# A change to a kernel

A Trainium2 kernel in raw Bass. Each change is traced through the code before it is run; then its result is given, and at the end why.

## The inputs

The reference program's inputs, by name, type and shape:

~~~text
x: float32 [6250, 256]
src: int32 [100000]
dst: int32 [100000]
L0_gnn_W: float32 [256, 256]
L0_gnn_bias: float32 [256]
L0_mix_Wqkv: float32 [256, 768]
L0_mix_Wproj: float32 [256, 256]
L0_mix_bproj: float32 [256]
L0_mix_ln_g: float32 [256]
L0_mix_ln_b: float32 [256]
L0_mix_Wg1: float32 [256, 64]
L0_mix_bg1: float32 [64]
L0_mix_Wg2: float32 [64, 256]
L0_mix_bg2: float32 [256]
L0_ffn_attention_mask: float32 [8, 1, 1, 512]
L0_ffn_wr: float32 [256, 1]
L0_ffn_br: float32 [1]
L0_ffn_w1: float32 [256, 1024]
L0_ffn_b1: float32 [1024]
L0_ffn_w2: float32 [1024, 256]
L0_ffn_b2: float32 [256]
~~~

## The kernel

This version passes the check below. Parts that the changes do not touch are left out, as marked.

~~~python
import itertools
import struct
from contextlib import ExitStack, contextmanager
import concourse.bass as bass
from concourse import mybir
F32 = mybir.dt.float32
BF16 = mybir.dt.bfloat16
F16 = mybir.dt.float16
I32 = mybir.dt.int32
ALU = mybir.AluOpType
ACT = mybir.ActivationFunctionType
AX = mybir.AxisListType
NODES, C, EDGES = 6250, 256, 100000
P = 125
NW = NODES // P
NPAIR = NW // 2
# ... lines 17 to 22 left out
HID = 4 * C
HC = HID // 128
KEEP = NODES // 2 - 1
# ... lines 26 to 29 left out
NB = 34
# ... lines 31 to 38 left out
PAD_ROW = NODES + 3 * NW - 1
LAG = 8
NXR = 4
DUE_MAX = 32000
# ... lines 43 to 55 left out
OWN_PARTS = 3
# ... lines 57 to 64 left out
RING = ROUND - 1
OWN = 98, 170, 242, 314, 386
NOWN = len(OWN)
OWN_FROM = FREED_ALONE + 2
OWN_UNTIL = 3
COPY_AHEAD = 2
# ... lines 71 to 77 stand in the diff
KEYS_AT = 42
SELF_AT = 44
DOWN_BY = 2
FIRST_LANES = (NB + LANES - 1) // LANES
USED_LANES = (NBLK * GROUP + LANES - 1) // LANES
MAINS_FIRST = (4, 16)
# ... lines 84 to 86 left out
EARLY = 768
KT_BANK = (4, 5)
EARLY_LOG = 8
SPRAY = 112
SPILL = 4
# ... lines 92 to 97 stand in the diff
            return ctx.enter_context(nc.sbuf_tensor(name, shape, dt))
        def sem(name):
            return ctx.enter_context(nc.semaphore(name))
        bank = [ctx.enter_context(nc.psum_tensor(f"bank{i}", [128, 512], F32)) for i in range(8)]
        big_t = sb("big_t", [128, NW, C])
        big_g = sb("big_g", [128, NW, C])
        xnT = big_t[:, :, 0:2 * P].rearrange("p w (c n) -> p w c n", c=2)
# ... lines 105 to 113 left out
        qkv = gath[:, NB - 6:NB, :].rearrange("p s c -> p (s c)").bitcast(F32).rearrange("p (c n) -> p c n", c=2)
# ... lines 115 to 133 left out
        ident = sb("ident", [128, 128])
# ... lines 135 to 137 left out
        ones = sb("ones", [128, 256])
# ... lines 139 to 148 left out
        Wqc = sb("Wqc", [128, 2, C])
        diag = WqT[:, :, :].rearrange("p a c -> p (a c)").rearrange("p (u n) -> p u n", u=4)
        proj = sb("proj", [128, 2, C])
# ... lines 152 to 154 left out
        w1_sb = sb("w1_sb", [128, 2, HID])
# ... lines 156 to 186 left out
        parts = sb("parts", [P, OWN_PARTS, 2, C], F16)
        gate_tmp = sb("gate_tmp", [128, NBLK])
        hg = gate_tmp[0:P, 2 * P:2 * P + 2 * GH].rearrange("p (j n) -> p j n", j=2)
        due_row = gate_tmp[0:1, :].bitcast(I32)
        own_rows = Wg2_b[0:NOWN, :].bitcast(I32)
# ... lines 192 to 201 stand in the diff
        vv_all = sb("vv", [128, 2, C + 2])
        x_n = vv_all[0:P, :, :]
# ... lines 204 to 209 stand in the diff
        ctxn = lnb_wide
        marks = lnb_wide[0:P, 0, 0:(1 << COARSE) - 1]
        reached_i = lnb_wide[0:P, 1, 0:(1 << COARSE) - 1].bitcast(I32)
        reached = lnb_wide[0:P, 1, 0:32].bitcast(BF16)[:, 0:(1 << COARSE) - 1]
        xt = h_s
# ... lines 215 to 224 left out
        zT = vv_all[:, :, :].rearrange("p a n -> p (a n)")[:, 0:2 * P].rearrange("p (c n) -> p c n", c=2)
# ... lines 226 to 237 left out
        eqsum = sb("eqsum", [P, 1])
        thr = sb("thr", [P, 2])
        want = sb("want", [P, 2])
        tmp1 = nwt[:, 0, 0:LEVELS]
        above = nwt[:, 1, 0:LEVELS + 1]
# ... lines 243 to 249 stand in the diff
        s_xr = [sem(f"s_xr{j}") for j in range(NXR)]
# ... lines 251 to 256 stand in the diff
        block = ctx.enter_context(nc.Block())
        src_v, dst_v = (of[0:EP * EW].rearrange("(p j) -> p j", p=EP) for of in (src, dst))
        src_s, dst_s = (of[EP * EW:EDGES].rearrange("(p a) -> p a", a=1) for of in (src, dst))
        held = [of[:, :, :].rearrange("p a c -> p (a c)") for of in (w1_sb, w2_sb)]
        held_at = (NW * HCH // 2 + 63) // 64 * 64
# ... lines 262 to 267 left out
        def turned_x(m, ahead=1):
            n = ahead * 2 * P
            if m < HELD:
                flat = held[m // 8][:, m % 8 * 2 * P:m % 8 * 2 * P + n]
                return flat.rearrange("p (w c n) -> p w c n", w=ahead, c=2)
# ... lines 273 to 278 stand in the diff
        hands = [(c, lo, hi) for c in range(1, GROUPS) for lo, hi in ((0, EP - c * LANES), (EP - c * LANES, EP))]
        def at_head(eng, first, end):
            return nc.Fori(first, end, engines=(eng.engine,), head_slot={eng.engine: 0})
        @contextmanager
        def counted(eng, name, first, end):
# ... lines 284 to 292 left out
        @block.sync
        def _(sp):
# ... lines 295 to 299 left out
            sp.wait_ge(s["pads"], 2)
            for to, of in ((e_int, src_s), (col_of, dst_s)):
                sp.dma_start(to[0:EP:EP // (GROUPS * SPARE), EW:EW + 1], of).then_inc(s["edges"], 16)
            for q in range(NXL):
                for lo, hi in halves:
# ... lines 305 to 311 stand in the diff
                (br_bc[:, :], br.rearrange("(a n) -> a n", a=1).to_broadcast([P, 1])),
            ]
            for to, of in late:
                sp.dma_start(to, of).then_inc(s["wload"], 16)
            with nc.allow_non_contiguous_dma(reason="a short vector onto partitions"):
                sp.dma_start(b1_sb[:, :], b1.rearrange("(c p) -> p c", p=128)).then_inc(s["wload"], 16)
            sp.wait_ge(s["hist"], NHIST + 1)
            sp.wait_ge(s["xstore"], HELD)
# ... lines 320 to 328 stand in the diff
                sp.dma_start(dealt_keys[to:to + hi - lo, c * HAND:(c + 1) * HAND],
                             ranked_keys[lo:hi, c * HAND:(c + 1) * HAND]).then_inc(s["dealt"], 16)
            def table_rows(m):
                n = m % NPARTS
                sp.wait_ge(s["split"], m + 1)
                for lo, hi in row_parts:
# ... lines 335 to 346 stand in the diff
            with nc.allow_non_contiguous_dma(reason="row numbers of one block, two from each partition"):
                for k in range(NOWN):
                    q = OWN[k]
                    sp.dma_start(own_rows[k:k + 1, :].rearrange("a (p u) -> a p u", u=GROUP),
                                 col_of[:, q * GROUP:(q + 1) * GROUP]).then_inc(s["turned"], 16)
            rows = [sp.alloc_register(f"own_row{n}") for n in range(AT_ONCE)]
            def gather_own(k, lo, hi):
                for n in range(lo, hi):
                    if n % AT_ONCE == 0:
                        sp.load(rows, own_rows[k:k + 1, n:n + AT_ONCE])
                    row = sp.snap(rows[n % AT_ONCE], min_val=0, max_val=NODES - 1)
                    sp.dma_start(gath[n // GROUP:n // GROUP + 1, RING * GROUP + n % GROUP, :],
                                 table[bass.ds(row, 1), :]).then_inc(s["own"], 16)
            freed, given = RING, 0
            for q in range(NBLK):
# ... lines 362 to 367 left out
                sp.sem_inc(s["arrived"], 1)
                free = RING + q + 1 - LAG
                if freed < free and freed < NBLK and (q < FREED_ALONE or q % FREED_BY == 0):
                    due = sp.value_load(due_row[0:1, q:q + 1], min_val=1, max_val=DUE_MAX)
                    sp.wait_ge(s["visits"], due)
                    sp.sem_inc(s["freed"], free - freed)
                    freed = free
                if k < NOWN:
                    first = OWN[k - 1] + 1 if k else OWN_FROM
                    end = OWN[k] + 1 - OWN_UNTIL
                    if q == OWN_FROM:
                        sp.wait_ge(s["vdone"], 1)
# ... lines 380 to 384 left out
                    if is_own(q + COPY_AHEAD):
                        to = (q + COPY_AHEAD) % RING
                        sp.wait_ge(s["own"], 16 * GEDGE * (k + 1))
                        assert freed > q + COPY_AHEAD
# ... lines 389 to 394 left out
        @block.gpsimd
        def _(g):
            g.iota(iota_i[:, :], pattern=[[1, 128]], base=0, channel_multiplier=0).then_inc(s["const"], 1)
            g.iota(part_i[:, :], pattern=[[0, 1]], base=0, channel_multiplier=1).then_inc(s["const"], 1)
            g.memset(ident[:, :], 0.0).then_inc(s["const"], 1)
            g.memset(ones[:, :], 1.0).then_inc(s["const"], 1)
            g.memset(zeros[:, :], 0.0).then_inc(s["const"], 1)
            g.memset(vv_all[:, :, C:C + 1], 1.0).then_inc(s["const"], 1)
            g.wait_ge(s["const"], 6)
            g.affine_select(out=ident[:, :], in_=ident[:, :], compare_op=ALU.not_equal, fill=1.0, base=0,
                            pattern=[[-1, 128]], channel_multiplier=1).then_inc(s["const2"], 1)
            g.affine_select(out=lower[:, :], in_=ones[:, 0:128], compare_op=ALU.is_gt, fill=0.0, base=0,
                            pattern=[[1, 128]], channel_multiplier=-1).then_inc(s["const2"], 1)
            g.affine_select(out=heads[:, :], in_=ones[:, 0:128], compare_op=ALU.is_ge, fill=0.0, base=0,
                            pattern=[[-32, 4], [0, 32]], channel_multiplier=1).then_inc(s["const2"], 1)
            g.wait_ge(s["const2"], 3)
# ... lines 411 to 417 stand in the diff
                g.tensor_scalar(diag[:, 2 + o, :], ident[:, :], b_col[:, o:o + 1], None, ALU.mult).then_inc(s["diag"], 1)
            done = [0]
            def step(ins):
                done[0] += 1
                ins.then_inc(s["roots"], 1)
                g.wait_ge(s["roots"], done[0])
# ... lines 424 to 432 left out
            g.sem_inc(s["stats"], 1)
# ... lines 434 to 436 left out
            g.sem_inc(s["ratio"], 1)
            g.wait_ge(s["guess"], 2)
            refined(r2[:, :], nwt[:, 0, :], nwt[:, 1, :])
            g.sem_inc(s["stats"], 1)
# ... lines 441 to 447 left out
            for q in range(NBLK):
                if q * GROUP == FIRST_LANES * LANES:
                    g.wait_ge(s["tabs"], 2)
                if q == ROUND - 6 // GROUP:
                    g.wait_ge(s["vdone"], 1)
                if is_own(q):
                    continue
                g.wait_ge(s["freed"], q + 1)
# ... lines 456 to 460 left out
        @block.scalar
        def _(a):
            for n, free in (("zT", 1), ("gelu", 1)):
                a.sem_inc(s[n], free)
            first = [
                (W_in[:, :, :], W.rearrange("(o p) i -> p o i", p=128)),
                (qkv[:, :, :], Wqkv.rearrange("(c p) n -> p c n", p=128)),
# ... lines 468 to 501 left out
            a.activation(WT[:, :, :], bank[0][:, :].rearrange("p (c n) -> p c n", c=2), ACT.Copy).then_inc(s["wev"], 1)
            a.activation(WqT[:, :, :], bank[1][:, :].rearrange("p (c n) -> p c n", c=2), ACT.Copy).then_inc(s["wev"], 1)
# ... lines 504 to 509 left out
            def stored(m):
                a.wait_ge(s["tp"], m + 1)
                if m == HELD:
                    a.wait_ge(s["hist"], NHIST + 1)
                a.activation(turned_x(m)[:, 0, :, :], bank[m % 2][:, 0:2 * P].rearrange("p (c n) -> p c n", c=2),
                             ACT.Copy).then_inc(s["xstore"], 1)
# ... lines 516 to 518 left out
                a.activation(hg[:, j, :], bank[2][0:P, 0:GH], ACT.Identity,
                             scale=r2[:, m:m + 1]).then_inc(s["hgv"], 1)
            def activated(m):
                a.wait_ge(s["gtp"], m + 1)
                a.activation(hgT[0:GH, m % 2, :], bank[7][0:GH, 0:P], ACT.Gelu, bias=bg1_t[:, :]).then_inc(s["ghT"], 1)
# ... lines 524 to 529 stand in the diff
            a.wait_ge(s["bg1"], 1)
            a.wait_ge(s["stats"], 2)
            for m in range(NW):
                if m + 1 < NW:
                    stored(m + 1)
                if m:
                    activated(m - 1)
# ... lines 537 to 542 stand in the diff
            gate_out(NW - 1)
            def h_out(m):
                j = m % 2
                n = m % NPARTS
                a.wait_ge(s["main"], m + 1)
                if m >= 2:
                    a.wait_ge(s["split"], m - 1)
                if m >= NPARTS:
                    a.wait_ge(s_tab[n], tab_landed(m, n))
                a.activation(h_s[:, j, :], bank[j][0:P, 0:C], ACT.Identity, scale=norm[:, m:m + 1])
                a.activation(part_of(n)[:, 0, :], bank[j][0:P, 0:C], ACT.Identity,
                             scale=norm[:, m:m + 1]).then_inc(s["hev"], 1)
            def exponents(m):
                j = m % 2
                a.wait_ge(s_xr[m % NXR], m // NXR * 16 + 16)
                if m >= 2:
                    a.wait_ge(s["ctxp"], m - 1)
                a.activation(x_n[:, j, 0:C], x_raw[:, m % NXR, :], ACT.Identity, bias=nmr[:, m:m + 1],
                             scale=rstd[:, m:m + 1]).then_inc(s["xnr"], 1)
                a.wait_ge(s["kv"], m + 1)
                a.activation(ek[:, j, :], bank[4 + j][0:P, 0:C], ACT.Exp).then_inc(s["ekv"], 1)
# ... lines 564 to 568 left out
            def x_rows(m):
                if m >= NXR:
                    a.wait_ge(s["xnr"], m - NXR + 1)
                a.dma_start(x_raw[:, m % NXR, :], x_v[:, m, :]).then_inc(s_xr[m % NXR], 16)
            a.wait_ge(s["moved"], 16 * (HELD // 8))
# ... lines 574 to 589 stand in the diff
                    if n < NW:
                        h_out(n)
                if m == SELF_AT:
                    for n in range(NPARTS):
                        a.wait_ge(s_tab[n], tab_landed(NW, n))
                    loads(0, 0)
            a.wait_ge(s["ctxp"], NW)
            for half in range(2):
                a.activation(key_sums[:, half, :], bank[6 + half][:, 0:C], ACT.Copy).then_inc(s["sumcp"], 1)
            a.wait_ge(s["sumtp"], 1)
            a.activation(key_sums_t[:, :, :], bank[4][:, :].rearrange("p (c n) -> p c n", c=2), ACT.Copy).then_inc(s["sumtc"], 1)
            def hidden(m):
                a.wait_ge(s["ztp"], m + 2)
                a.activation(zT[:, :, :], bank[4][:, 0:2 * P].rearrange("p (c n) -> p c n", c=2),
                             ACT.Copy).then_inc(s["zT"], 1)
# ... lines 605 to 610 left out
            def window(w, j, first=False, last=False):
                if not last:
                    loads(w + 1, 1 - j)
                a.wait_ge(s["sum"], w + 1)
                a.wait_ge(s["x1"], w + 1)
# ... lines 616 to 622 stand in the diff
                window(i * 2 + 1, 1)
                window(i * 2 + 2, 0)
            window(NW - 1, 1, last=True)
            hidden(NW - 1)
            for lo, hi in out_groups:
                a.wait_ge(s["final"], hi)
                a.dma_start(out_v[SPRAY:P, lo:hi, :], big_g[SPRAY:P, lo:hi, :]).then_inc(s["outs"], 16)
        @block.tensor
# ... lines 631 to 637 stand in the diff
                for u in range(HCH):
                    last = t.matmul(bank[3][:, 0:NW], hot_row[:, u // RUN, :, u % RUN], hot_win[:, u // RUN, :, u % RUN],
                                    start=False, stop=False, skip_group_check=True)
                last.then_inc(s["hist"], 1)
            histogram(0)
# ... lines 643 to 645 left out
            for o in range(2):
                t.matmul(bank[2][0:P, o * 128:(o + 1) * 128], ones[:, 0:P], diag[:, o, :], start=True, stop=True)
                t.matmul(bank[2][0:1, C + o * 128:C + (o + 1) * 128], ones[:, 0:1], diag[:, 2 + o, :], start=True, stop=True)
            for c in range(2):
                for o in range(2):
                    t.transpose(bank[0][:, c * C + o * 128:c * C + (o + 1) * 128],
                                W_in[:, o, c * 128:(c + 1) * 128], ident[:, :])
            for c in range(2):
                for o in range(2):
                    last = t.transpose(bank[1][:, c * C + o * 128:c * C + (o + 1) * 128],
                                       qkv[:, o, c * 128:(c + 1) * 128], ident[:, :])
# ... lines 657 to 661 left out
            def turn(m):
# ... lines 663 to 665 left out
                for c in range(2):
                    last = t.transpose(bank[m % 2][:, c * P:(c + 1) * P], xn[:, m % 2, c * 128:(c + 1) * 128], ident[0:P, 0:P])
                last.then_inc(s["tp"], 1)
            def hidden(m):
                t.wait_ge(s["xstore"], m + 1)
                if m:
                    t.wait_ge(s["hgv"], m)
                for c in range(2):
                    last = t.matmul(bank[2][0:P, 0:GH], turned_x(m)[:, 0, c, :], Wg1_g[:, c, :],
                                    start=c == 0, stop=c == 1)
# ... lines 676 to 687 stand in the diff
                if m:
                    t.wait_ge(s["ghT"], m)
                t.transpose(bank[7][0:GH, 0:P], hg[:, m % 2, :], ident[0:P, 0:P]).then_inc(s["gtp"], 1)
            def gate(m):
                t.wait_ge(s["ghT"], m + 1)
                if m:
                    t.wait_ge(s["gate"], m)
                for half in range(2):
                    last = t.matmul(bank[6][:, half * P:(half + 1) * P], Wg2_b[:, half * 128:(half + 1) * 128], hgT[:, m % 2, :],
# ... lines 697 to 716 left out
            def main(m):
                j = m % 2
                if m >= 2:
                    t.wait_ge(s["hev"], m - 1)
                for c in range(2):
                    t.matmul(bank[j][0:P, 0:C], xnT[:, m, c, :], WT[:, c, :], start=c == 0, stop=False)
                t.matmul(bank[j][0:P, 0:C], ones_b[0:65, 0:P], rows_h[:, :], start=False, stop=True).then_inc(s["main"], 1)
            def keys_of(m):
# ... lines 725 to 733 stand in the diff
                t.wait_ge(s["ekv"], m + 1)
                for half in range(2):
                    last = t.matmul(bank[6 + half][:, 0:C + 1], ek[:, j, half * 128:(half + 1) * 128], x_n[:, j, 0:C + 1],
                                    start=m == 0, stop=m == NW - 1, skip_group_check=True)
                last.then_inc(s["ctxp"], 1)
# ... lines 739 to 745 stand in the diff
                last = t.transpose(bank[3][0:1, C + half * 128:C + (half + 1) * 128], kmax[:, half:half + 1], ident[:, :])
            last.then_inc(s["kmt"], 1)
# ... lines 748 to 754 stand in the diff
                    t.matmul(bank[3][:, 64:64 + 2 * (NW - 1)], heads[:, :], tiles_below[:, :, :].rearrange("p a w -> p (a w)"),
                             start=True, stop=True).then_inc(s["cntp"], 1)
                keys_of(m)
                if m:
                    contexts(m - 1)
                for n in range(MAINS_FIRST[1] + 2 * m, MAINS_FIRST[1] + 2 * m + 2):
                    if n < NW:
                        main(n)
            contexts(NW - 1)
            t.wait_ge(s["sumcp"], 2)
            for c in range(2):
                for half in range(2):
                    last = t.transpose(bank[4][:, c * C + half * 128:c * C + (half + 1) * 128],
                                       key_sums[:, half, c * 128:(c + 1) * 128], ident[:, :])
            last.then_inc(s["sumtp"], 1)
            t.wait_ge(s["sumtc"], 1)
            for half in range(2):
                for c in range(2):
                    last = t.matmul(bank[5][:, half * 128:(half + 1) * 128], key_sums_t[:, c, half * 128:(half + 1) * 128],
                                    qkv[:, c, 2 * C + half * 128:2 * C + (half + 1) * 128], start=c == 0, stop=c == 1)
            last.then_inc(s["vdone"], 1)
            loops = itertools.count()
            def sums(w, j, nth):
# ... lines 778 to 784 left out
                with counted(t, f"sums{next(loops)}", first, end) as (q, upto):
# ... lines 786 to 788 left out
                    t.wait_ge(s["arrived"], upto)
                    slots, hot_slots = bass.ds(q % RING, 1), bass.ds(made % HOTS, 1)
                    for u in range(GROUP):
# ... lines 792 to 795 left out
                        if u == 0:
                            last.wait_op(s["oh"], t.lower_val(made), "sem-ge")
                    last.then_inc(s["visits"], 1)
                t.matmul(bank[0][:, 0:8], ident_b[:, :], zeros_b[:, 0:8],
                         start=False, stop=True, skip_group_check=True).then_inc(s["sum"], 1)
            def attention(m):
                t.wait_ge(s["og"], m + 1)
                for half in range(2):
                    for c in range(2):
                        last = t.matmul(bank[1][:, half * P:(half + 1) * P], Wqc[:, c, half * 128:(half + 1) * 128],
                                        xnT[:, bass.ds(m, 1), c, :].rearrange("p a n -> p (a n)"), start=c == 0, stop=c == 1)
                last.then_inc(s["op"], 1)
            def project(m):
                t.wait_ge(s["og"], m + 2)
                t.wait_ge(s["xm"], m + 2)
                for c in range(2):
                    last = t.matmul(bank[3][0:P, 0:C], ogT[:, c, :], proj[:, c, :], start=c == 0, stop=c == 1)
                last.then_inc(s["pp"], 1)
            def count_marks(m):
                t.wait_ge(s["ge"], m + 1)
                return t.matmul(bank[2][0:P, 0:(1 << COARSE) - 1], ones_b[0:P, 0:P], reached[:, :],
                                start=False, stop=False, skip_group_check=True)
            def turn_z(m, count=True):
# ... lines 819 to 822 left out
                for c in range(2):
                    last = t.transpose(bank[4][:, c * P:(c + 1) * P], z[:, c * 128:(c + 1) * 128], ident[0:P, 0:P])
                last.then_inc(s["ztp"], 1)
            def up(m):
                t.wait_ge(s["zT"], m + 2)
                t.wait_ge(s["gelu"], m * HC + 1)
                for k in range(HC):
                    for c in range(2):
                        last = t.matmul(bank[5 + k // 4][:, (k % 4) * P:(k % 4 + 1) * P],
                                        w1_sb[:, c, k * 128:(k + 1) * 128], zT[:, c, :], start=c == 0, stop=c == 1)
# ... lines 833 to 843 left out
            def window(w, j, nth, first=False, last=False):
# ... lines 845 to 847 left out
                if not last:
                    attention(w + 1)
                if not first:
                    up(w - 1)
                if not first and not last:
# ... lines 853 to 859 stand in the diff
            t.wait_ge(s["ctxn"], 1)
            for c in range(2):
                for half in range(2):
                    last = t.matmul(bank[4][:, c * C + half * 128:c * C + (half + 1) * 128],
                                    WqT[:, half, c * 128:(c + 1) * 128], ctxn[:, half, :], start=True, stop=True)
            last.then_inc(s["wqcp"], 1)
            t.wait_ge(s["wqcd"], 1)
            t.matmul(bank[2][0:P, 0:(1 << COARSE) - 1], ident_b[0:P, 0:P], zeros_b[0:P, 0:(1 << COARSE) - 1],
                     start=True, stop=False, skip_group_check=True)
# ... lines 869 to 875 stand in the diff
            window(NW - 1, 1, NPAIR - 1, last=True)
            count_marks(NW - 1)
            t.matmul(bank[2][0:P, 0:(1 << COARSE) - 1], ident_b[0:P, 0:P], zeros_b[0:P, 0:(1 << COARSE) - 1],
                     start=False, stop=True, skip_group_check=True).then_inc(s["cntp"], 1)
            for n in range(SEARCH):
                t.wait_ge(s["csum"], n + 1)
                t.matmul(bank[0][0:P, 0:LEVELS], ones_b[0:P, 0:P], csum[:, 0:LEVELS], start=True, stop=True).then_inc(s["cntp"], 1)
# ... lines 883 to 885 left out
            t.matmul(bank[0][0:P, 0:1], ones[0:P, 0:P], gsum[:, :], start=True, stop=True)
# ... lines 887 to 890 left out
        @block.vector
        def _(v):
            made = [0]
            def step(ins):
                made[0] += 1
                ins.then_inc(s["chain"], 1)
                v.wait_ge(s["chain"], made[0])
            v.sem_inc(s["xm"], 2)
            nc.vector.memset(e_int[:, EW:EC], PAD_ROW).then_inc(s["pads"], 1)
            nc.vector.memset(col_of[:, EW:EC], 0).then_inc(s["pads"], 1)
            v.wait_ge(s["const"], 6)
            step(nc.vector.memset(hgT[GH:GH + 1, :, :], 1.0))
            step(nc.vector.tensor_copy(iota_f[:, :], iota_i[:, :]))
            step(nc.vector.tensor_copy(iota_b[:, :], iota_f[:, :]))
            step(nc.vector.tensor_copy(part_f[:, :], part_i[:, :]))
            step(nc.vector.tensor_scalar(minus_row[:, :], iota_f[:, 0:NW], -float(1 << ROWBITS), None, ALU.mult))
# ... lines 907 to 913 stand in the diff
            step(nc.vector.tensor_tensor(sign_i[:, :], lane_i[:, :].to_broadcast([128, 8]), sign_t[:, :], ALU.logical_shift_right))
            step(nc.vector.tensor_scalar(sign_t[:, :], sign_i[:, :], 1, None, ALU.logical_shift_right))
            step(nc.vector.tensor_tensor(sign_t[:, 1:8], sign_t[:, 1:8], sign_i[:, 1:8], ALU.bitwise_xor))
            step(nc.vector.tensor_copy(sign_t[:, 0:1], sign_i[:, 0:1]))
            step(nc.vector.tensor_scalar(sign_t[:, :], sign_t[:, :], 1, None, ALU.bitwise_and))
# ... lines 919 to 943 left out
            def split_row(rows, made_of, ready):
                v.wait_ge(s[made_of], ready)
                for k in range(3):
                    step(nc.vector.tensor_copy(rows[32 * k:32 * k + 1, :], row_f[:, :]))
                    if k < 2:
                        step(nc.vector.tensor_copy(row_part[:, :], row_f[:, :]))
                        step(nc.vector.tensor_tensor(row_f[:, :], row_f[:, :], row_part[:, :], ALU.subtract))
# ... lines 951 to 970 left out
            dealt_at, kmax_at = [0, 0], [0]
            def next_look():
                if dealt_at[0]:
                    return dealt_at[0] + 4 + PEEK_DEALT * (peeks[0] - dealt_at[1])
# ... lines 975 to 983 stand in the diff
                nc.vector.tensor_tensor(hi_out, lo_in, hi_in, ALU.max).then_inc(s["chain"], 1)
                made[0] += 2
                v.wait_ge(s["chain"], made[0])
                cur.reverse()
                if open_keys:
                    stages[0] += quarters
                    if peeks[0] < NPAIR and stages[0] >= next_look():
# ... lines 991 to 1002 stand in the diff
            def swap_blocks():
                step(nc.vector.transpose(cur[1][:, :], cur[0][:, :]))
                cur.reverse()
            def turn_lanes(m):
# ... lines 1007 to 1040 left out
            def statistics():
# ... lines 1042 to 1045 left out
                step(nc.vector.tensor_copy(row_f[:, :], bank[2][0:1, C:2 * C]))
# ... lines 1047 to 1050 left out
                v.sem_inc(s["guess"], 1)
            def second_guess():
                v.wait_ge(s["ratio"], 1)
                first_guess(r2[:, :], nwt[:, 0, :], nwt[:, 1, :])
                v.sem_inc(s["guess"], 1)
# ... lines 1056 to 1083 left out
            v.sem_inc(s["ranked"], 1)
# ... lines 1085 to 1091 left out
            v.sem_inc(s["normd"], 1)
            peek()
            split_row(rows_h, "wtp", 1)
            v.sem_inc(s["rowsh"], 1)
            peek()
            dealt_at[:] = stages[0], peeks[0]
            v.wait_ge(s["dealt"], 16 * len(hands))
# ... lines 1099 to 1111 left out
            assert peeks[0] == NPAIR and 0 < kmax_at[0] < stages[0]
# ... lines 1113 to 1128 left out
            for n, side in ((0, ALU.max), (1, ALU.min)):
                step(nc.vector.tensor_reduce(ends_of[:, n, :], other[:, :].rearrange("p (f l) -> p f l", l=LANES), AX.X, side))
            for n in range(2):
                step(nc.vector.tensor_tensor(below[:, :, :],
                                             ends_of[:, n:n + 1, :].to_broadcast([128, NW - 1, LANES]),
                                             bound_row[:, 0:NW - 1].rearrange("p (w n) -> p w n", n=1).to_broadcast([128, NW - 1, LANES]),
                                             ALU.is_lt))
                last = nc.vector.tensor_reduce(tiles_below[:, n, :], below[:, :, :], AX.X, ALU.add)
# ... lines 1137 to 1142 left out
            for half in (64, 32):
                for n, side in ((0, ALU.min), (1, ALU.max)):
                    step(nc.vector.tensor_tensor(tiles[0:half, n, :], tiles[0:half, n, :], tiles[half:2 * half, n, :], side))
# ... lines 1146 to 1155 left out
            step(nc.vector.tensor_tensor_scan(upto[:, 0:NW - 1], ones[0:LANES, 0:NW - 1], shared[:, 0:NW - 1], 0.0, ALU.mult, ALU.add))
# ... lines 1157 to 1162 left out
            step(nc.vector.tensor_tensor(begun,
                                         block_no[0:LANES, :].rearrange("p (k n) -> p k n", n=1).to_broadcast([LANES, ROUND, NW - 1]),
                                         begin[:, 1:NW].rearrange("p (n w) -> p n w", n=1).to_broadcast([LANES, ROUND, NW - 1]),
                                         ALU.is_ge))
            step(nc.vector.tensor_tensor(begun, begun,
                                         shared[:, 0:NW - 1].rearrange("p (n w) -> p n w", n=1).to_broadcast([LANES, ROUND, NW - 1]),
                                         ALU.mult))
            step(nc.vector.tensor_reduce(sums_due, begun, AX.X, ALU.add))
            nc.vector.scalar_tensor_tensor(visits_due[0:LANES, :], sums_due, float(1 + HOTS), block_no[0:LANES, :],
                                           ALU.add, ALU.add).then_inc(s["due"], 1)
            v.wait_ge(s["due"], 1)
            for n in ("x1", "og", "yv"):
                v.sem_inc(s[n], 1)
# ... lines 1176 to 1180 left out
            def hots(m, bounds):
                first, end, before = bounds
                row_base = minus_row[:, bass.ds(m, 1)]
                with counted(v, f"hots{next(loops)}", first, end) as (q, upto):
# ... lines 1185 to 1187 left out
                    v.wait_ge(s["visits"], made)
# ... lines 1189 to 1194 left out
                    last.then_inc(s["oh"], 1)
# ... lines 1196 to 1209 left out
            def summed(w):
# ... lines 1211 to 1217 left out
                v.sem_inc(s["issued"], 1)
                nc.vector.tensor_tensor(agg[:, :], agg[:, :], unscale[:, :], ALU.mult).then_inc(s["xh"], 1)
                v.wait_ge(s["xh"], w * 2 + 2)
                v.sem_inc(s["issued"], 1)
                nc.vector.tensor_tensor(x1[:, :], agg[:, :], xm[:, :], ALU.add).then_inc(s["x1"], 1)
            def normed(w):
# ... lines 1224 to 1227 left out
                v.sem_inc(s["issued"], 1)
# ... lines 1229 to 1247 left out
                nc.vector.tensor_tensor(base_of(w), x1[:, :], z[:, :], ALU.add).then_inc(s["base"], 1)
                v.wait_ge(s["zwt"], w + 1)
                nc.vector.scalar_tensor_tensor(wz[:, wi], wz1[:, :], 0.0, br_bc[:, :], ALU.add, ALU.add).then_inc(s["base"], 1)
                v.wait_ge(s["base"], w * 2 + 2)
# ... lines 1252 to 1256 left out
            def window(w, j, nth, last=False):
                bounds = None if last else bounds_of(w + 1)
                summed(w)
                normed(w)
                if not last:
                    gated(w + 1)
                    hots(w + 1, bounds)
# ... lines 1264 to 1270 stand in the diff
            for half in range(2):
                last = nc.vector.scalar_tensor_tensor(ctxn[:, half, :], bank[5][:, half * 128:(half + 1) * 128], rden[:, half:half + 1],
                                                      heads[:, :], ALU.mult, ALU.mult)
                if half == 0:
                    step(last)
            last.then_inc(s["ctxn"], 1)
            v.wait_ge(s["wqcp"], 1)
            nc.vector.tensor_scalar(Wqc[:, :, :], bank[4][:, :].rearrange("p (c n) -> p c n", c=2), 0.5, None,
                                    ALU.mult).then_inc(s["wqcd"], 1)
            v.wait_ge(s["wqcd"], 1)
# ... lines 1281 to 1295 left out
            with at_head(nc.vector, 0, NPAIR - 1) as i:
                window(i * 2 + 1, 1, i + 1)
                window(i * 2 + 2, 0, i + 1)
            window(NW - 1, 1, NPAIR, last=True)
            v.wait_ge(s["base"], 2 * NW)
# ... lines 1301 to 1317 left out
            for part in range(2):
# ... lines 1319 to 1328 left out
                for bit in range(first_bit, -1, -DIGIT):
                    step(nc.vector.tensor_tensor(scr[:, :, :], half_k[:, part:part + 1, :].to_broadcast([P, LEVELS, NW]),
                                                 tmp1[:, :].rearrange("p (a n) -> p a n", n=1).to_broadcast([P, LEVELS, NW]),
                                                 ALU.is_ge))
                    with nc.allow_low_precision(reason="counts up to 50 are exact"):
                        nc.vector.tensor_reduce(csum[:, 0:LEVELS], scr[:, :, :], AX.X, ALU.add).then_inc(s["csum"], 1)
# ... lines 1335 to 1347 left out
                    if bit:
                        step(nc.vector.scalar_tensor_tensor(tmp1[:, :], above[:, LEVELS:LEVELS + 1].to_broadcast([P, LEVELS]),
# ... lines 1350 to 1354 left out
            step(nc.vector.tensor_tensor_scan(mask[:, 2, :], ones[0:P, 0:NW], mask[:, 1, :], 0.0, ALU.mult, ALU.add))
# ... lines 1356 to 1373 left out
def kernel(**inputs):
# ... lines 1375 to 1380 left out
    for name in _INS:
        a = _np.ascontiguousarray(inputs[name])
        arrays[f"in_{name}"] = a
        args.append(nc.dram_tensor(f"in_{name}", a.shape, _mybir.dt.from_np(a.dtype), kind="ExternalInput").ap())
    args.append(nc.dram_tensor("out_0", (NODES, C), _mybir.dt.float32, kind="ExternalOutput").ap())
# ... lines 1386 to 1388 left out
~~~

## The check

Each version is built for the chip and then run in the instruction-level simulator with its race detector on. The run must end, and the outputs must be finite and agree with the reference within bounds. A version can fail by a data race, a semaphore race, a deadlock, NaN or inf, wrong values, a read of memory that it has not written, or a refusal by the build. The simulator fills memory that was never written with NaN and refuses most reads of bytes that still belong to an earlier tile.

## Change 1, to the kernel above

~~~diff
--- before.py
+++ after.py
@@ -71,7 +71,8 @@
 AT_ONCE = 8
 NB_KT = 2
 PEEK_FROM, PEEK, PEEK_LEAD = 10, 12, -26
-PEEK_DEALT, KMAX_AFTER = 10, 16
+PEEK_DEALT, KMAX_AFTER = 10, 4
+NKB = 4
 HELD = 24
 HIST_AT = (1, 11, 20)
 WSS_AT = 2
@@ -92,6 +93,7 @@
 def gps_layer(nc, x, src, dst, W, bias, Wqkv, Wproj, bproj, ln_g, ln_b, Wg1, bg1, Wg2, bg2,
               wr, br, w1, b1, w2, b2, out):
     table = nc.dram_tensor("table", (NODES, PART), F16, kind="Internal").ap()
+    keys_kept = nc.dram_tensor("keys_kept", (NODES, C), F32, kind="Internal").ap()
     ctx = ExitStack()
     with ctx:
         def sb(name, shape, dt=F32):
@@ -192,10 +194,8 @@
         table_of = sb("table_of", [P, 1])
         hgT = gate_tmp[0:GH + 1, 0:2 * P].rearrange("p (j n) -> p j n", j=2)
         kmax = sb("kmax", [128, 2])
-        kpart = sb("kpart", [128, NPAIR, 2])
         row_f = lnb_wide[0:1, :, :].rearrange("p a c -> p (a c)")
         ones_b = sb("ones_b", [128, 128], BF16)
-        rows_b = sb("rows_b", [65, C], BF16)
         rows_h = sb("rows_h", [65, C], BF16)
         row_part = Wg1_in[0:1, :, :].rearrange("p a c -> p (a c)").bitcast(BF16)
         ek = xn
@@ -204,6 +204,10 @@
         key_sums = Wqc
         key_sums_t = W_in
         more_parts = Wqc[0:P, :, :].rearrange("p n c -> p (n c)").bitcast(F16).rearrange("p (n a c) -> p n a c", n=2, a=2)
+        key_max = proj[0:P, :, :]
+        keys_out = [vv_all[0:P, :, 0:C], Wqc[0:P, :, :]]
+        key_buf = w1_sb[:, :, :].rearrange("p c n -> p (c n)").rearrange("p (k n) -> p k n", k=NKB)
+        ident_low = ones[0:P + 1, 128:128 + P]
         def part_of(n):
             return parts[:, n, :, :] if n < OWN_PARTS else more_parts[:, n - OWN_PARTS, :, :]
         rden = sb("rden", [128, 2])
@@ -243,7 +247,7 @@
         coef = spent[:, 10 * NW:11 * NW]
         names = ("edges wload wdown wmain const const2 wtp wev hotr hist stats roots guess ratio normd rowsh wss wsc diag nwt bn bna bg1 kps cntp chain "
                  "counted tabs final issued outs xn tp hid main hgv gtp ghT gps gate hev split xstore "
-                 "moved kT kmaxd cntd kmt kmx kmr kv ekv xnr ctxp sumcp sumtp sumtc vdone ctxn wqcp wqcd pads ranked dealt oh arrived visits freed due duerow selfused "
+                 "moved kT kmaxd cntd kmt kmx kept krow acct kv ekv xnr ctxp sumcp sumtp sumtc vdone ctxn wqcp wqcd pads ranked dealt oh arrived visits freed due duerow selfused "
                  "op og pp xb xm sum xh low x1 st nt zed ge zwt ztp zT hp gelu yp yv base halves csum own staged turned").split()
         s = {n: sem("s_" + n) for n in names}
         s_block = [sem(f"s_block{k}") for k in range(RING)]
@@ -251,6 +255,8 @@
         s_hself = [sem(f"s_hself{j}") for j in range(2)]
         s_xt = [sem(f"s_xt{j}") for j in range(2)]
         s_tab = [sem(f"s_tab{j}") for j in range(NPARTS)]
+        s_ks = [sem(f"s_ks{j}") for j in range(NB_KT)]
+        s_kr = [sem(f"s_kr{j}") for j in range(NKB)]
         s_x = [sem(f"s_in{j}") for j in range(NXL)]
         def tab_landed(m, n):
             return 32 * len(range(n, m, NPARTS))
@@ -273,6 +279,7 @@
             return xnT[:, m:m + ahead, :, :]
         x_v = x.rearrange("(p w) c -> p w c", w=NW)
         out_v = out.rearrange("(p w) c -> p w c", w=NW)
+        kept_v = keys_kept.rearrange("(p w) c -> p w c", w=NW)
         tab_v = table.rearrange("(p w) c -> p w c", w=NW)
         out_groups = [(0, 2), (2, 5)] + [(g * 5, g * 5 + 5) for g in range(1, 9)] + [(45, 48), (48, 50)]
         row_parts = ((0, SPRAY), (SPRAY, P))
@@ -305,7 +312,6 @@
                     sp.dma_start(big_g[lo:hi, q * XCH:(q + 1) * XCH, :],
                                  x_v[lo:hi, q * XCH:(q + 1) * XCH, :]).then_inc(s_x[q], 16)
             late = [
-                (proj[:, :, :], Wproj.rearrange("(c p) n -> p c n", p=128)),
                 (bproj_bc[:, :], bproj.rearrange("(a n) -> a n", a=1).to_broadcast([P, C])),
                 (b2_bc[:, :], b2.rearrange("(a n) -> a n", a=1).to_broadcast([P, C])),
                 (wr_bc[:, :], wr.rearrange("n a -> a n").to_broadcast([P, C])),
@@ -320,9 +326,6 @@
             for n in range(HELD // 8):
                 sp.dma_start(big_t[:, n * 8:(n + 1) * 8, 0:2 * P],
                              held[n][:, 0:8 * 2 * P].rearrange("p (w c) -> p w c", w=8)).then_inc(s["moved"], 16)
-            sp.wait_ge(s["moved"], 16 * (HELD // 8))
-            sp.wait_ge(s["kT"], HELD // 2)
-            sp.dma_start(w1_sb[:, :, :], w1.rearrange("(c p) n -> p c n", p=128)).then_inc(s["wload"], 16)
             sp.wait_ge(s["ranked"], 1)
             for c, lo, hi in hands:
                 to = (lo + c * LANES) % EP
@@ -335,12 +338,17 @@
                     sp.dma_start(tab_v[lo:hi, m, :], part_of(n)[lo:hi, :, :].rearrange("p a c -> p (a c)")).then_inc(s_tab[n], 16)
             for m in range(NW):
                 table_rows(m)
+                if m == MAINS_FIRST[1]:
+                    sp.wait_ge(s["acct"], 1)
+                    sp.dma_start(proj[:, :, :], Wproj.rearrange("(c p) n -> p c n", p=128)).then_inc(s["wload"], 16)
             sp.wait_ge(s["tabs"], 1)
             sp.sem_inc(s["freed"], RING)
             sp.wait_ge(s["due"], 1)
             sp.wait_ge(s["gate"], NW)
             sp.dma_start(due_row[0:1, :].rearrange("a (i k) -> a i k", k=ROUND), visits_due[0:NROUND, :]).then_inc(s["duerow"], 16)
             sp.wait_ge(s["xnr"], NW)
+            sp.wait_ge(s["kv"], NW)
+            sp.dma_start(w1_sb[:, :, :], w1.rearrange("(c p) n -> p c n", p=128)).then_inc(s["wdown"], 16)
             sp.dma_start(w2_sb[:, :, :], w2.rearrange("(c p) n -> p c n", p=128)).then_inc(s["wdown"], 16)
             sp.wait_ge(s["duerow"], 16)
             sp.wait_ge(s["tabs"], 2)
@@ -411,7 +419,9 @@
             g.affine_select(out=heads[:, :], in_=heads[:, :], compare_op=ALU.is_ge, fill=0.0, base=31,
                             pattern=[[32, 4], [0, 32]], channel_multiplier=-1).then_inc(s["const2"], 1)
             g.tensor_copy(ident_b[:, :], ident[:, :]).then_inc(s["const2"], 1)
-            g.wait_ge(s["const2"], 5)
+            g.affine_select(out=ones[:, 128:256], in_=ident[:, :], compare_op=ALU.not_equal, fill=1.0, base=-P,
+                            pattern=[[0, 128]], channel_multiplier=1).then_inc(s["const2"], 1)
+            g.wait_ge(s["const2"], 6)
             g.wait_ge(s["wsc"], 1)
             for o in range(2):
                 g.tensor_scalar(diag[:, o, :], ident[:, :], wun[:, o:o + 1], None, ALU.mult).then_inc(s["diag"], 1)
@@ -524,6 +534,16 @@
             def gate_out(m):
                 a.wait_ge(s["gps"], m + 1)
                 a.activation(big_g[:, m, 0:2 * P], bank[6][:, 0:2 * P], ACT.Tanh, scale=0.5).then_inc(s["gate"], 1)
+            def keep_keys(i):
+                j = i % 2
+                a.wait_ge(s["kT"], i + 1)
+                if i >= NB_KT:
+                    a.wait_ge(s_ks[j], 16 * (i // NB_KT))
+                    a.wait_ge(s["kmaxd"], i - NB_KT + 1)
+                a.activation(keys_out[j], bank[KT_BANK[j]][0:P, :].rearrange("p (u c) -> p u c", u=2),
+                             ACT.Copy).then_inc(s["kept"], 1)
+                a.wait_ge(s["kept"], i + 1)
+                a.dma_start(kept_v[:, 2 * i:2 * i + 2, :], keys_out[j]).then_inc(s_ks[j], 16)
             scaled(0)
             scaled(1)
             stored(0)
@@ -537,6 +557,8 @@
                 hidden_out(m)
                 if m + 2 < NW:
                     scaled(m + 2)
+                if m % 2:
+                    keep_keys(m // 2)
                 if m:
                     gate_out(m - 1)
             activated(NW - 1)
@@ -574,16 +596,30 @@
             a.wait_ge(s["kT"], HELD // 2)
             for m in range(NXR):
                 x_rows(m)
+            def kept_rows(i):
+                a.dma_start(key_buf[0:P, i % NKB, :].rearrange("p (u c) -> p u c", u=2),
+                            kept_v[:, 2 * i:2 * i + 2, :]).then_inc(s_kr[i % NKB], 16)
             a.wait_ge(s["normd"], 1)
-            for n in range(0, MAINS_FIRST[0]):
+            for n in range(0, OWN_PARTS):
                 h_out(n)
+            for j in range(NB_KT):
+                a.wait_ge(s_ks[j], 16 * len(range(j, NPAIR, NB_KT)))
+            for n in range(OWN_PARTS, MAINS_FIRST[0]):
+                h_out(n)
+            for i in range(NKB):
+                kept_rows(i)
             a.wait_ge(s["kmt"], 1)
             a.activation(row_f[:, :], bank[3][0:1, C:2 * C], ACT.Copy, scale=-1.0).then_inc(s["kmx"], 1)
+            a.wait_ge(s["kmx"], 1)
+            a.dma_start(key_buf[P:P + 1, :, :].rearrange("p k (u c) -> p (k u) c", u=2),
+                        row_f.rearrange("a (n c) -> a n c", n=1).to_broadcast([1, 2 * NKB, C])).then_inc(s["krow"], 16)
             a.activation(table_of[:, :], zeros[0:P, 0:1], ACT.Exp)
             for n in range(*MAINS_FIRST):
                 h_out(n)
             for m in range(NW):
                 exponents(m)
+                if m % 2 and m // 2 + NKB < NPAIR:
+                    kept_rows(m // 2 + NKB)
                 if m and m + NXR - 1 < NW:
                     x_rows(m + NXR - 1)
                 for n in range(MAINS_FIRST[1] + 2 * m, MAINS_FIRST[1] + 2 * m + 2):
@@ -616,7 +652,7 @@
                 a.activation(low[:, :], bank[0][0:P, C:2 * C], ACT.Identity, scale=norm[:, bass.ds(w, 1)]).then_inc(s["low"], 1)
                 if not first:
                     hidden(w - 1)
-            a.wait_ge(s["wload"], 16 * 7)
+            a.wait_ge(s["wload"], 16 * 6)
             a.activation(table_of[:, :], zeros[0:P, 0:1], ACT.Gelu_apprx_tanh)
             window(0, 0, first=True)
             with at_head(nc.scalar, 0, NPAIR - 1) as i:
@@ -631,7 +667,7 @@
         def _(t):
             for n, free in (("selfused", 2), ("visits", HOTS), ("op", 1), ("pp", 1), ("ztp", 1), ("yp", 1)):
                 t.sem_inc(s[n], free)
-            t.wait_ge(s["const2"], 5)
+            t.wait_ge(s["const2"], 6)
             t.matmul(bank[3][:, 0:NW], ident_b[:, :], zeros_b[:, 0:NW], start=True, stop=False, skip_group_check=True)
             def histogram(n):
                 t.wait_ge(s["hotr"], n + 1)
@@ -676,12 +712,11 @@
                 last.then_inc(s["hid"], 1)
             def keys(i):
                 if i >= NB_KT:
-                    t.wait_ge(s["kmaxd"], i - NB_KT + 1)
-                for half in range(2):
+                    t.wait_ge(s["kept"], i - NB_KT + 1)
+                for u in range(2):
                     for c in range(2):
-                        last = t.matmul(bank[KT_BANK[i % NB_KT]][:, half * 2 * P:(half + 1) * 2 * P].rearrange("p (w n) -> p w n", w=2),
-                                        qkv[:, c, C + half * 128:C + (half + 1) * 128], turned_x(2 * i, 2)[:, :, c, :],
-                                        start=c == 0, stop=c == 1)
+                        last = t.matmul(bank[KT_BANK[i % NB_KT]][0:P, u * C:(u + 1) * C], turned_x(2 * i + u)[:, 0, c, :],
+                                        qkv[:, c, C:2 * C], start=c == 0, stop=c == 1)
                 last.then_inc(s["kT"], 1)
             def turn_gate(m):
                 t.wait_ge(s["hgv"], m + 1)
@@ -725,9 +760,9 @@
                 j = m % 2
                 if m >= 2:
                     t.wait_ge(s["ekv"], m - 1)
-                for c in range(2):
-                    t.matmul(bank[4 + j][0:P, 0:C], xnT[:, m, c, :], qkv[:, c, C:2 * C], start=c == 0, stop=False)
-                t.matmul(bank[4 + j][0:P, 0:C], ones_b[0:65, 0:P], rows_b[:, :], start=False, stop=True).then_inc(s["kv"], 1)
+                t.wait_ge(s_kr[m // 2 % NKB], 16 * (m // 2 // NKB + 1))
+                t.matmul(bank[4 + j][0:P, 0:C], ident_low, key_buf[0:P + 1, m // 2 % NKB, j * C:(j + 1) * C],
+                         start=True, stop=True).then_inc(s["kv"], 1)
             def contexts(m):
                 j = m % 2
                 t.wait_ge(s["xnr"], m + 1)
@@ -739,7 +774,16 @@
             t.wait_ge(s["xstore"], NW)
             t.wait_ge(s["moved"], 16 * (HELD // 8))
             t.wait_ge(s["rowsh"], 1)
-            for n in range(0, MAINS_FIRST[0]):
+            for n in range(0, MAINS_FIRST[0] // 2):
+                main(n)
+            t.wait_ge(s["kmaxd"], NPAIR)
+            t.wait_ge(s["kept"], NPAIR)
+            for half in range(2):
+                for u in range(2):
+                    last = t.transpose(bank[KT_BANK[0]][:, (2 * half + u) * P:(2 * half + u + 1) * P],
+                                       key_max[:, u, half * 128:(half + 1) * 128], ident[0:P, 0:P])
+            last.then_inc(s["acct"], 1)
+            for n in range(MAINS_FIRST[0] // 2, MAINS_FIRST[0]):
                 main(n)
             t.wait_ge(s["kmaxd"], NPAIR + 1)
             for half in range(2):
@@ -748,7 +792,7 @@
             t.wait_ge(s["gate"], NW)
             for n in range(*MAINS_FIRST):
                 main(n)
-            t.wait_ge(s["kmr"], 1)
+            t.wait_ge(s["krow"], 16)
             for m in range(NW):
                 if m == KEYS_AT:
                     t.wait_ge(s["counted"], 1)
@@ -853,7 +897,7 @@
                     down(w - 1)
                 if not last:
                     project(w + 1)
-            t.wait_ge(s["wload"], 16 * 7)
+            t.wait_ge(s["wload"], 16 * 6)
             t.wait_ge(s["due"], 1)
             t.wait_ge(s["hev"], NW)
             sums(0, 0, 0)
@@ -869,7 +913,7 @@
             attention(0)
             project(0)
             window(0, 0, 0, first=True)
-            t.wait_ge(s["wdown"], 16)
+            t.wait_ge(s["wdown"], 32)
             with t.Fori(0, NPAIR - 1) as i:
                 window(i * 2 + 1, 1, i)
                 window(i * 2 + 2, 0, i + 1)
@@ -907,7 +951,6 @@
             step(nc.vector.tensor_scalar(part_no[:, :], part_f[:, :], float(ROUND), -float(LAG), ALU.mult, ALU.add))
             step(nc.vector.tensor_scalar(block_no[:, :], iota_f[:, 0:ROUND], part_no[:, :], None, ALU.add))
             step(nc.vector.memset(ones_b[:, :], 1.0))
-            step(nc.vector.memset(rows_b[:, :], 0.0))
             step(nc.vector.memset(rows_h[:, :], 0.0))
             step(nc.vector.tensor_scalar(sign_t[:, :], iota_f[:, 0:8], -1.0, 0.0, ALU.add, ALU.max))
             step(nc.vector.tensor_scalar(lane_i[:, :], part_i[:, :], LANES - 1, None, ALU.bitwise_and))
@@ -975,9 +1018,13 @@
                 return PEEK * (peeks[0] - PEEK_FROM) - PEEK_LEAD
             def peek():
                 n = peeks[0]
-                v.wait_ge(s["kT"], n + 1)
-                nc.vector.tensor_reduce(kpart[:, n, :], bank[KT_BANK[n % NB_KT]][:, 0:4 * P].rearrange("p (h n) -> p h n", h=2),
-                                        AX.X, ALU.max).then_inc(s["kmaxd"], 1)
+                v.wait_ge(s["kept"], n + 1)
+                block = keys_out[n % NB_KT]
+                if n:
+                    v.wait_ge(s["kmaxd"], n)
+                    nc.vector.tensor_tensor(key_max[:, :, :], key_max[:, :, :], block, ALU.max).then_inc(s["kmaxd"], 1)
+                else:
+                    nc.vector.tensor_copy(key_max[:, :, :], block).then_inc(s["kmaxd"], 1)
                 peeks[0] += 1
             def exchange(lo_in, hi_in, lo_out, hi_out, quarters=4, open_keys=True):
                 nc.vector.tensor_tensor(lo_out, lo_in, hi_in, ALU.min).then_inc(s["chain"], 1)
@@ -991,12 +1038,10 @@
                         peek()
                         if peeks[0] == NPAIR:
                             kmax_at[0] = stages[0] + KMAX_AFTER
-                            v.wait_ge(s["kmaxd"], NPAIR)
-                            nc.vector.tensor_reduce(kmax[:, :], kpart[:, :, :].rearrange("p i h -> p h i"), AX.X,
-                                                    ALU.max).then_inc(s["kmaxd"], 1)
                     elif stages[0] == kmax_at[0]:
-                        split_row(rows_b, "kmx", 1)
-                        v.sem_inc(s["kmr"], 1)
+                        v.wait_ge(s["acct"], 1)
+                        nc.vector.tensor_reduce(kmax[:, :], bank[KT_BANK[0]][:, 0:4 * P].rearrange("p (h n) -> p h n", h=2),
+                                                AX.X, ALU.max).then_inc(s["kmaxd"], 1)
             def distance(d):
                 a, b = (k[:, :].rearrange("p (n two d) -> p n two d", two=2, d=d) for k in cur)
                 exchange(a[:, :, 0, :], a[:, :, 1, :], b[:, :, 0, :], b[:, :, 1, :])
@@ -1264,7 +1309,7 @@
                     fed(w - 1)
                     mixed(w + 1, 1 - j, nth)
             hots(0, bounds_of(0))
-            v.wait_ge(s["wload"], 16 * 7)
+            v.wait_ge(s["wload"], 16 * 6)
             v.wait_ge(s["vdone"], 1)
             for half in range(2):
                 step(nc.vector.reciprocal(rden[:, half:half + 1], bank[6 + half][:, C:C + 1]))
~~~

### Trace

1. The diff, hunk by hunk.
 - Constants: KMAX_AFTER 16 to 4; NKB=4.
 - DRAM `keys_kept` [6250,256].
 - `kpart` and `rows_b` go. Views arrive: `key_max` on proj, `keys_out` on vv_all and Wqc, `key_buf` on w1_sb, `ident_low` on ones.
 - Semaphores kept, krow, acct, s_ks[2], s_kr[4]; view `kept_v`.
 - SP: Wproj leaves `late` and follows acct at m=16; w1 moves after kv>=NW and counts on wdown; the waits on moved and kT go.
 - GpSimd: ones[:,128:256] rewritten; const2 reaches 6.
 - ScalarE: `keep_keys`, `kept_rows`, krow DMA; wload 7 to 6.
 - TensorE: key products now node-major; transposes into bank 4; `keys_of` is one matmul; wdown 32.
 - VectorE: `peek` maximises SBUF blocks; kmax is reduced from bank 4; rows_b work goes.

2. Counts. wload: `late` holds bproj, b2, wr, br (4), then b1 (5), then Wproj (6), so 96. wdown: w1 and w2 give 32, and `t.wait_ge(s["wdown"], 32)` takes the whole total. `up` first runs after that wait, since `window(0, 0, 0, first=True)` skips `up`. Nine semaphores are added; the names list has 101, so the total stays below the 256 on the core, of which some are reserved, with the short arrays. SBUF shrinks.

3. `ident_low` = ones[0:126,128:253]. The select computes p-125, keeps ident where it is nonzero, and fills 1.0 at p=125. Row 125 is therefore all ones and rows 0..124 are identity. With key_buf[0:126], the matmul gives key row plus row 125, which holds the negated maximum. `ident` itself was finished before `wait_ge(const2,3)`. TensorE waits const2>=6. Does another reader need ones in columns 128..255? The printed readers use 0:128, 0:P, 0:NW and 0:NW-1; some lines are left out.

4. `keep_keys`, i=0: waits kT>=1, copies bank 4 [125,512] to vv_all[0:125,:,0:256], and increments kept; the DMA waits kept>=1. i=2: waits s_ks[0]>=16 (DMA 0 landed) and kmaxd>=1 (peek 0 read it). i=24: s_ks[0]>=192, which is 12 earlier DMAs, and kmaxd>=23. One DMA per semaphore is in flight, as the Trainium skill's DMA page wants. The ones column C of vv_all is not touched.

5. Bank reuse: `keys(i)` for i>=2 waits kept>=i-1, so block i-2 has been evacuated. Output u*256..+256 at partitions 0..124 fits one bank. Each half opens with start=c==0 and closes at c==1 before the next starts, so no open group loses its bits.

6. Could the new ScalarE waits form a cycle? `keep_keys(i)` needs kmaxd>=i-1, peek i-2, which needs kept>=i-1, made by `keep_keys(i-2)`. Before, `keys(i)` on TensorE waited the same kmaxd>=i-1. Peek 0 now needs ScalarE at m=1 rather than kT 1; kT 1 already needed `stored(1)`, after `stats`>=2. The placement of `keys` in TensorE's gate loop is left out. `gate(m-1)` needs only gate_out(m-2), issued one ScalarE trip earlier, so ordinary placement closes.

7. `peek`: first copies, then maximises in place, each waiting kmaxd>=n for its own predecessor. Both inputs start at partition 0. After 25 peeks kmaxd is 25. TensorE waits kmaxd>=25 and kept>=25, then transposes [125,128] pieces of key_max to bank 4 columns 0..499, in order 2*half+u. The reduce "(h n)", h=2, n=250, takes exactly u=0,1 of each half. It waits acct, then increments kmaxd to 26, and TensorE waits 26 before `kmax` is transposed and before bank 4 is written by `keys_of(0)`.

8. Does acct wait on something behind VectorE? Before it come rowsh, main(0) and main(1), neither with a hev wait, and peeks already made. rowsh precedes `dealt_at`, while the explicit peeks there force the 25th to come later. No cycle appears. The condition `stages[0] == kmax_at[0]` needs an exact landing four quarters on. The default `quarters=4` lands there on the next full exchange; callers with other quarters are partly left out. An odd mixture would skip it and hang, which the printed assert would not catch.

9. Wqc and vv_all handover. h_out(3) is the first write of `more_parts`. It follows both s_ks waits: 13*16=208 and 12*16=192, so DMA reads are finished. It also needs main>=4, and main(2), main(3) follow kmaxd>=25, so VectorE's reads are finished. h_out(0..2) use `parts`. `exponents(0)` writes x_n after kmt, later still.

10. key_buf is all of w1_sb: 4*512=2048 columns. Held x rows lived there; ScalarE has waited moved>=48 and kT>=12 before `kept_rows`, and `hidden` matmuls on those rows were consumed by hidden_out. All keys_kept writes landed through the s_ks waits, which come before `kept_rows(0)`. Later trips: after exponents(1), which waited kv>=2, `kept_rows(4)` refills slot 0, used by keys_of(0) and keys_of(1) only. The last is m=41, i=24, slot 0. keys_of(48) waits s_kr[0]>=16*7=112: blocks 0,4,...,24 are seven. Correct.

11. Row 125: row_f is 256 floats since lnb_wide has two 128-wide halves. The krow DMA waits kmx, writes eight copies, and TensorE waits krow>=16. Row refills touch partitions 0..124 only, so row 125 persists. Does VectorE overwrite lnb_wide while the DMA reads? Formerly VectorE's own split ordered that. `ctxn` is written after vdone, which follows krow on TensorE. `marks` and `reached` share these bytes with ctxn, which is live until wqcp; their initial writes are among the left-out lines.

12. proj: key_max is free once acct fires; SP waits acct before Wproj. SP reaches it after table_rows(16), whose split comes from main(16), issued after `krow`; acct came earlier. w1's reload waits kv>=50, so every key_buf read is finished. The dropped SP waits on moved and kT guarded only w1 in print; ScalarE holds its own copies.

13. Weighing: no printed fault was found. The riskiest new access is key_buf reuse over w1_sb, closed by kv in `exponents` and `wait_ge(s["kv"], NW)`. Residual risk lies in the exact hit of kmax_at and in unseen aliases of vv_all, Wqc or the upper half of ones. The forecast is a pass.

Verdict before the run: it passes the check (chance of passing: 71 in 100).

### Result

The version passed the check.

## Why change 1 passed

A near version failed with a data race:

~~~text
PsumBankConflict: PSUM bank conflict (core 0): DVE READ(bank4) and the earlier Activation READ(bank4) both use PSUM bank 4, partitions 0-31, and nothing orders them: the earlier instruction is Activation instruction #126 and engine DVE is only synchronized with Activation instructions through #121.
Prior Instruction I-14635 : ACT Activation wait:S[s_kT]>=1 out=[dt.float32@vv_set:[[516, 125], [258, 2], [1, 256]]] in=[dt.float32@bank4_set:[[512, 125], [1, 512]], 0, 1, 0] func=ActivationFunctionType.Copy  update:S[s_kept]++1
[cut]
~~~

From that version to this one (the hunks that bear on the fault; 2 others are left out):

~~~diff
--- before.py
+++ after.py
@@ -540,4 +540,5 @@
                 if i >= NB_KT:
                     a.wait_ge(s_ks[j], 16 * (i // NB_KT))
+                    a.wait_ge(s["kmaxd"], i - NB_KT + 1)
                 a.activation(keys_out[j], bank[KT_BANK[j]][0:P, :].rearrange("p (u c) -> p u c", u=2),
                              ACT.Copy).then_inc(s["kept"], 1)
@@ -712,5 +713,4 @@
             def keys(i):
                 if i >= NB_KT:
-                    t.wait_ge(s["kmaxd"], i - NB_KT + 1)
                     t.wait_ge(s["kept"], i - NB_KT + 1)
                 for u in range(2):
@@ -1019,11 +1019,11 @@
             def peek():
                 n = peeks[0]
-                v.wait_ge(s["kT"], n + 1)
-                block = bank[KT_BANK[n % NB_KT]][0:P, :]
+                v.wait_ge(s["kept"], n + 1)
+                block = keys_out[n % NB_KT]
                 if n:
                     v.wait_ge(s["kmaxd"], n)
-                    nc.vector.tensor_tensor(key_max, key_max, block, ALU.max).then_inc(s["kmaxd"], 1)
+                    nc.vector.tensor_tensor(key_max[:, :, :], key_max[:, :, :], block, ALU.max).then_inc(s["kmaxd"], 1)
                 else:
-                    nc.vector.tensor_copy(key_max, block).then_inc(s["kmaxd"], 1)
+                    nc.vector.tensor_copy(key_max[:, :, :], block).then_inc(s["kmaxd"], 1)
                 peeks[0] += 1
             def exchange(lo_in, hi_in, lo_out, hi_out, quarters=4, open_keys=True):
~~~

The likeliest break was PSUM banks 4 and 5, which TensorE writes with key blocks while two other engines want the result. Here ScalarE alone reads a key block from PSUM: `keep_keys` waits `a.wait_ge(s["kT"], i + 1)` and copies bank 4 or 5 into `keys_out`. VectorE's `peek` waits `v.wait_ge(s["kept"], n + 1)` and reads that SBUF copy. `a.wait_ge(s["kmaxd"], i - NB_KT + 1)` keeps ScalarE off a copy that VectorE has not yet used, and `t.wait_ge(s["kept"], i - NB_KT + 1)` keeps TensorE off a bank not yet copied out. In the printed lines VectorE itself reads bank 4 only after `acct`, which TensorE raises after `t.wait_ge(s["kept"], NPAIR)`.

In the near version `peek` waited `kT` and read `bank[KT_BANK[n % NB_KT]]`, beside ScalarE's copy that waited `kT>=1` too. The message names exactly that copy, "both use PSUM bank 4, partitions 0-31". The DVE side is cut; it is likely `peek`.

The rule is in the message, and the Trainium skill's PSUM page agrees: two engines on one bank and quadrant collide, reads against reads included. So the near version would also be at risk on a chip; not run there.

The trace in hindsight. The forecast was right. Steps 4, 5 and 7 carry it: `kmaxd` before a copy is overwritten, `kept` before a bank is rewritten, `kept>=25` before bank 4 is reused. No step asks whether ScalarE and VectorE read one bank at once, and step 7 never cites `v.wait_ge(s["kept"], n + 1)`.

Step 2 is false: "the names list has 101"; it has 99. Its claim about 256 also rests on array lengths whose values are not printed, such as RING. Step 6 says that `gate(m-1)` needs only gate_out(m-2); it also waits `ghT`, which `activated(m-1)` raises earlier in the same ScalarE trip, so the conclusion stands. Step 3's list of readers omits the printed `ones[:, 0:1]`, which lies below column 128 too.

Steps 3, 6, 8 and 11 leaned on left-out lines: readers of `ones`, placement of `keys`, callers' `quarters`, writers of `marks`. The run met no hang, which settles 6 and the `kmax_at` doubt of 8; the simulator found no conflict or wrong value for 3 and 11.

To carry over. When a second engine is added as reader of a PSUM bank, check that its read is ordered against the first reader as well as the writer; here, reading the SBUF copy after its own semaphore removed the pair.
